# A change to a kernel

A Trainium2 kernel in raw Bass. Each change is traced through the code before it is run; then its result is given, and at the end why.

## The inputs

From the reference program:

~~~python
kernel_name = 'mk_xattn_ffn_d1_seqx_r8_d83af4'
~~~

The reference program's inputs, by name, type and shape:

~~~text
x: float32 [64, 64, 256]
ctx_2048: float32 [64, 64, 256]
mask_BxS2_ik0: int32 [64, 64]
L0_xattn_Wq: float32 [256, 256]
L0_xattn_bq: float32 [256]
L0_xattn_Wk: float32 [256, 256]
L0_xattn_bk: float32 [256]
L0_xattn_Wv: float32 [256, 256]
L0_xattn_bv: float32 [256]
L0_xattn_Wo: float32 [256, 256]
L0_xattn_bo: float32 [256]
L0_xattn_ln_gamma: float32 [256]
L0_xattn_ln_beta: float32 [256]
L0_xattn_residual_scale: float32 []
L0_ffn_norm_w: float32 [256]
L0_ffn_w_gv: float32 [2048, 256]
L0_ffn_w_out: float32 [256, 1024]
~~~

## The kernel

This version passes the check below. Parts that the changes do not touch are left out, as marked.

~~~python
from contextlib import ExitStack
import numpy as np
import concourse.bass as bass
from concourse import mybir
ALU = mybir.AluOpType
ACT = mybir.ActivationFunctionType
AX = mybir.AxisListType
F32 = mybir.dt.float32
BF16 = mybir.dt.bfloat16
F32R = mybir.dt.float32r
I32 = mybir.dt.int32
P = 128
BATCH, SEQ, D = 64, 64, 256
HEADS, HD = 16, 16
HIDDEN = 1024
TOKENS = BATCH * SEQ
GROUP = 512
GROUPS = TOKENS // GROUP
TILES = GROUP // P
KC = D // P
HC = HIDDEN // P
HPC = HEADS // KC
VS = HD + 1
EPS = 1e-5
QB = 127.0
SCORE_CLIP = 50.0
EXP_HIGH = float(np.exp(np.float64(SCORE_CLIP)))
EXP_LOW = float(np.exp(np.float64(-SCORE_CLIP)))
PROBS_EPS = 1e-8
ROUND = 1.5 * 2.0 ** 23
Z_TURN_AT = 5
SCORE_BANK = (0, 1, 2)
WEIGH_BANK = (1, 2, 0, 1)
X_BANK, AV_BANK, Q_BANK, O_BANK, K_BANK, V_BANK = (2, 0), (2, 0), (1, 1), (2, 0), (2, 0), (1, 2)
def nth(step, per_step, i):
    return step * per_step + i + 1
def build_program(nc, x, ctxT, maskT, wqT, wkT, wvT, woT, bqc, bkc, bvc, bo, gamma, beta, rscale,
                  norm_w, wgvT, woutT, ident, out):
    stack = ExitStack()
    with stack:
        def sb(name, shape, dtype=F32):
            return stack.enter_context(nc.sbuf_tensor(name, shape, dtype))
        def sem(name):
            return stack.enter_context(nc.semaphore(name))
        w_q, w_k, w_v, w_o = (sb(n, [P, KC, D]) for n in ("w_q", "w_k", "w_v", "w_o"))
        w_q2, w_k2, w_v2 = ([sb(f"{n}_{part}", [P, KC, D], F32R) for part in ("high", "low")] for n in ("w_q", "w_k", "w_v"))
        w_gv8 = sb("w_gv8", [P, KC, 2 * HIDDEN], BF16)
        w_out8 = sb("w_out8", [P, HC, D], BF16)
        wraw = sb("wraw", [P, KC, 2 * HIDDEN])
        wraw2 = sb("wraw2", [P, HC, D])
        eye = sb("eye", [P, P])
        eye16 = sb("eye16", [P, P], BF16)
        ones = sb("ones", [P, P])
        bq_c, bk_c, bv_c = (sb(n, [P, KC]) for n in ("bq_c", "bk_c", "bv_c"))
        bv_rep = sb("bv_rep", [P, KC, P])
        bo_b, gamma_b, beta_b, norm_b = (sb(n, [P, D]) for n in ("bo_b", "gamma_b", "beta_b", "norm_b"))
# ... lines 57 to 61 left out
        wsum = sb("wsum", [P, 2])
        wscale = sb("wscale", [P, 2])
# ... lines 64 to 72 left out
        xh = sb("xh", [P, TILES, D])
# ... lines 74 to 80 left out
        xhT = sb("xhT", [P, KC, GROUP])
        ctx_2 = [sb(f"ctx_{part}", [P, KC, GROUP], F32R) for part in ("high", "low")]
        xhT_2 = [sb(f"xhT_{part}", [P, KC, GROUP], F32R) for part in ("high", "low")]
        qT = sb("qT", [P, KC, GROUP])
# ... lines 85 to 124 left out
        hq = sb("hq", [P, 2])
        hd = sb("hd", [P, 2])
        ht = wraw[:, 1, :].rearrange("p (b n) -> p b n", b=2)
        h8 = sb("h8", [P, 2, HIDDEN], BF16)
        h8T = sb("h8T", [P, HC, P], BF16)
        y_t = wraw2[:, TILES:2 * TILES, :]
        bank = [stack.enter_context(nc.psum_tensor(f"bank{i}", [P, GROUP], F32)) for i in range(3)]
        gv_ps = stack.enter_context(nc.psum_tensor("gv_ps", [P, 2, 2, GROUP], F32))
        ffn_ps = stack.enter_context(nc.psum_tensor("ffn_ps", [P, GROUP], F32))
        ffn16 = ffn_ps[:, :].bitcast(BF16)
        loaded_proj, loaded_rest, loaded_wffn = sem("loaded_proj"), sem("loaded_rest"), sem("loaded_wffn")
        x_loaded, ctx_loaded, xb_loaded = sem("x_loaded"), sem("ctx_loaded"), sem("xb_loaded")
        chain = sem("chain")
        wsum_ready, wtot_ready, wround_ready, wtern_ready = (sem(n) for n in ("wsum_ready", "wtot_ready", "wround_ready", "wtern_ready"))
        bvrep_ready, wobv_ready = sem("bvrep_ready"), sem("wobv_ready")
        pool_set, qbd_zeroed, vbd_set, eye16_ready = sem("pool_set"), sem("qbd_zeroed"), sem("vbd_set"), sem("eye16_ready")
        stats1_done, mv1_done, ve1_done, rstd1_done = (sem(n) for n in ("stats1_done", "mv1_done", "ve1_done", "rstd1_done"))
        xb_ready, xh_ready, xT_ready, xT_copied = sem("xb_ready"), sem("xh_ready"), sem("xT_ready"), sem("xT_copied")
        w_split, ctx_high, ctx_split, x_high, x_split = (sem(n) for n in ("w_split", "ctx_high", "ctx_split", "x_high", "x_split"))
        w_high = sem("w_high")
        q_ready, q_copied = sem("q_ready"), sem("q_copied")
# ... lines 146 to 150 left out
        weighed, zr_ready, av_ready = sem("weighed"), sem("zr_ready"), sem("av_ready")
# ... lines 152 to 169 left out
        N_PROJ, N_REST = 6, 8
        block = stack.enter_context(nc.Block())
        def steps(eng, first_step, step):
            first_step()
            with eng.Fori(1, GROUPS - 2) as k:
                step(k, True, True, True, True)
            step(GROUPS - 2, True, True, True, False)
            step(GROUPS - 1, True, True, False, False)
            step(GROUPS, False, True, False, False)
        def starts(k):
            return isinstance(k, int) and k == 0
        def low_part(queue, whole, parts, c, done):
            queue.tensor_tensor(parts[1][:, c, :], whole[:, c, :], parts[0][:, c, :].bitcast(F32), ALU.subtract).then_inc(done, 1)
        @block.sync
        def _(sp):
            def load_x(k):
                sp.dma_start(x_t[:, :, :], x_v[k]).then_inc(x_loaded, 16)
            def load_xb(k):
                sp.dma_start(xb[:, :, :], x_v[k]).then_inc(xb_loaded, 16)
            def load_ctx(k):
                for c in range(KC):
                    sp.dma_start(ctx_t[:, c, :], ctx_v[:, c, k, :]).then_inc(ctx_loaded, 16)
            sp.sem_inc(stored, 16 * TILES)
            load_x(0)
            sp.dma_start(eye[:, :], ident).then_inc(loaded_proj, 16)
            sp.dma_start(w_q[:, :, :], wqT.rearrange("(c p) n -> p c n", p=P)).then_inc(loaded_proj, 16)
            sp.dma_start(bq_c[:, :], bqc).then_inc(loaded_proj, 16)
            sp.dma_start(bk_c[:, :], bkc).then_inc(loaded_proj, 16)
            sp.dma_start(w_k[:, :, :], wkT.rearrange("(c p) n -> p c n", p=P)).then_inc(loaded_proj, 16)
            load_ctx(0)
            sp.dma_start(w_v[:, :, :], wvT.rearrange("(c p) n -> p c n", p=P)).then_inc(loaded_proj, 16)
            sp.dma_start(wraw[:, :, :], wgvT.rearrange("(c p) n -> p c n", p=P)).then_inc(loaded_wffn, 16)
            sp.dma_start(wraw2[:, :, :], woutT.rearrange("(c p) n -> p c n", p=P)).then_inc(loaded_wffn, 16)
            sp.dma_start(mask_i[:, :], maskT).then_inc(loaded_rest, 16)
            sp.dma_start(w_o[:, :, :], woT.rearrange("(c p) n -> p c n", p=P)).then_inc(loaded_rest, 16)
# ... lines 205 to 211 left out
            def spread_q(k, c):
                sp.wait_ge(q_copied, nth(k, KC, c))
                if c == 0 and starts(k):
                    sp.wait_ge(qbd_zeroed, 1)
                elif c == 0:
                    sp.wait_ge(scores_ready, nth(k - 1, 8, 7))
                for h in range(HPC):
                    sp.dma_start(q_bd[HD * h:HD * h + HD, c, h, :],
                                 qT[HD * h:HD * h + HD, c, :]).then_inc(q_spread[c], 16)
            def store(k, t):
                sp.wait_ge(y_ready, nth(k, TILES, t))
                sp.dma_start(out_v[k - 1][:, t, :], y_t[:, t, :]).then_inc(stored, 16)
# ... lines 224 to 243 left out
        def _(pool):
            def stand():
                pool.sem_inc(stood_pool, 1)
# ... lines 247 to 255 left out
            def ahead_norm(k):
                pool.wait_ge(mv1_done, nth(k, TILES, TILES - 1))
                nc.gpsimd.tensor_tensor(ve1[:, :], mv1[:, :, 1], c_eps[:, :], ALU.add).then_inc(ve1_done, 1)
                pool.wait_ge(ve1_done, nth(k, 1, 0))
                nc.gpsimd.tensor_tensor(rstd1[:, :], ve1[:, :], c_roots[:, 0, :], ALU.pow).then_inc(rstd1_done, 1)
                pool.wait_ge(rstd1_done, nth(k, 2, 0))
                nc.gpsimd.tensor_tensor(m_rstd1[:, :], mv1[:, :, 0], rstd1[:, :], ALU.mult).then_inc(rstd1_done, 1)
                pool.wait_ge(rstd1_done, nth(k, 2, 1))
                nc.gpsimd.tensor_tensor(neg_m_rstd1[:, :], m_rstd1[:, :], c_neg[:, :], ALU.mult).then_inc(norm1_ready, 1)
            def feed_scales(k):
                tt = nc.gpsimd.tensor_tensor
                pool.wait_ge(zscale_done, nth(k, 2, 0))
                tt(cg[:, :], zd[:, :], cs[:, :], ALU.mult).then_inc(cg_ready, 1)
                pool.wait_ge(cg_ready, nth(k, 1, 0))
                tt(cg_inv[:, :], cg[:, :], c_neg[:, :], ALU.pow).then_inc(floor_done, 1)
                tt(cgo[:, :], cg[:, :], c_out[:, :], ALU.mult).then_inc(floor_done, 1)
                pool.wait_ge(floor_done, nth(k, 3, 1))
                tt(h_floor[:, :], cg_inv[:, :], c_eps[:, :], ALU.mult).then_inc(floor_done, 1)
            def down_scale(k, t):
                c = slice(t % 2, t % 2 + 1)
                pool.wait_ge(hscale_done, nth(k, 2 * TILES, 2 * t))
                nc.gpsimd.tensor_tensor(hd[:, c], hm[:, c], cgo[:, t:t + 1], ALU.mult).then_inc(hd_ready, 1)
            def tops(k):
                if not starts(k):
                    pool.wait_ge(probs_ready, nth(k - 1, 6, 5))
                    pool.wait_ge(last_probs_ready, nth(k - 1, 2, 1))
                stand()
                nc.gpsimd.tensor_copy(top[:, :], top_all[:, bass.ds(k * TILES, TILES)]).then_inc(top_ready, 1)
            def clip_last(k):
                pool.wait_ge(top_ready, nth(k, 1, 0))
                for c in range(KC):
                    pool.wait_ge(exp_done, nth(k, 8, 6 + c))
                    stand()
                    p = probs[:, c * HPC:(c + 1) * HPC, TILES - 1, :]
                    nc.gpsimd.tensor_scalar(p, p, top[:, TILES - 1:TILES], EXP_LOW, ALU.min, ALU.max).then_inc(last_probs_ready, 1)
            def split_ctx(k):
                pool.wait_ge(ctx_high, nth(k, KC, 1))
                for c in range(KC):
                    low_part(nc.gpsimd, ctx_t, ctx_2, c, ctx_split)
            def split_x(k):
                pool.wait_ge(x_high, nth(k, KC, 1))
                for c in range(KC):
                    low_part(nc.gpsimd, xhT, xhT_2, c, x_split)
            def residual(k):
                pool.wait_ge(xb_loaded, 16 * (k + 1))
                stand()
                for t in range(TILES):
                    ins = nc.gpsimd.tensor_tensor(xb[:, t, :], xb[:, t, :], beta_b[:, :], ALU.add)
                ins.then_inc(xb_ready, 1)
            def out_norm(k):
                pool.wait_ge(mv2_done, nth(k, TILES, TILES - 1))
                stand()
                nc.gpsimd.tensor_scalar(ve2[:, :], mv2[:, :, 1], rs2[:, 0:1], EPS, ALU.mult, ALU.add).then_inc(ve2_done, 1)
                pool.wait_ge(ve2_done, nth(k, 1, 0))
                nc.gpsimd.tensor_tensor(rstd2[:, :], ve2[:, :], c_roots[:, 0, :], ALU.pow).then_inc(rstd2_ready, 1)
            def feed_norm(k):
                tt = nc.gpsimd.tensor_tensor
                pool.wait_ge(mv3_done, nth(k - 1, TILES, TILES - 1))
                stand()
                nc.gpsimd.tensor_scalar(sq3[:, 0, :], mv3[:, :, 1], 1.0, EPS, ALU.mult, ALU.add).then_inc(sq3_done, 1)
                for i in (1, 2):
                    nc.gpsimd.tensor_scalar(sq3[:, i, :], mv3[:, :, 1], 1.0 + EPS, EPS * EPS, ALU.mult, ALU.add).then_inc(sq3_done, 1)
                pool.wait_ge(sq3_done, nth(k - 1, 3, 2))
                tt(root3[:, :, :], sq3[:, :, :], c_roots[:, :, :], ALU.pow).then_inc(root3_done, 1)
# ... lines 320 to 322 left out
                tt(z_floor[:, :], root3[:, 2, :], c_epsq[:, :], ALU.mult)
                tt(cs[:, :], root3[:, 1, :], c_gv[:, :], ALU.mult).then_inc(norm3_ready, 1)
                tt(one_r1[:, :], root3[:, 0, :], ones[:, 0:TILES], ALU.add).then_inc(res_scale_ready, 1)
                tt(m_r1[:, :], root3[:, 0, :], mv3[:, :, 0], ALU.mult).then_inc(res_scale_ready, 1)
                pool.wait_ge(res_scale_ready, nth(k - 1, 3, 1))
                tt(neg_m_r1[:, :], m_r1[:, :], c_neg[:, :], ALU.mult).then_inc(res_scale_ready, 1)
            ahead_norm(0)
            nc.gpsimd.memset(q_bd[:, :, :, :], 0.0).then_inc(qbd_zeroed, 1)
# ... lines 331 to 356 left out
                    residual(k)
                if feed:
                    down_scale(k, 2)
                    down_scale(k, 3)
                if attend:
                    out_norm(k)
            def first_step():
                pool.wait_ge(bounds_ready, 1)
                tops(0)
                split_ctx(1)
                split_x(1)
                residual(0)
                ahead_norm(2)
                out_norm(0)
            steps(pool, first_step, step)
        @block.tensor
        def _(pe):
            for done, n in ((z8T_ready, 1), (gv_ready, 16), (h8T_ready, TILES), (y_ps_ready, TILES)):
                pe.sem_inc(done, n)
            def output_bias():
                pe.wait_ge(bvrep_ready, 1)
                for c in range(KC):
                    mm = nc.tensor.matmul(ffn_ps[:, 0:D], bv_rep[:, c, :], w_o[:, c, :], start=c == 0, stop=c == KC - 1)
                mm.then_inc(wobv_ready, 1)
            def weight_sums():
                pe.wait_ge(wsum_ready, 2)
                nc.tensor.matmul(gv_ps[:, 0, 0, 0:2], ones[:, :], wsum[:, :], start=True, stop=True).then_inc(wtot_ready, 1)
            def x_turn(k, c):
                if not starts(k):
                    pe.wait_ge(exp_done, nth(k - 1, 8, 5 + c))
                for t in range(TILES):
                    if c == 0:
                        pe.wait_ge(xh_ready, nth(k, TILES, t))
                    mm = nc.tensor.transpose(bank[X_BANK[c]][:, t * P:(t + 1) * P], xh[:, t, c * P:(c + 1) * P], eye[:, :])
                mm.then_inc(xT_ready, 1)
            def three_passes(where, still, moving, split=None):
                passes = [(i, a, b) for a, b in ((0, 0), (1, 0), (0, 1)) for i in range(KC)]
                for n, (i, a, b) in enumerate(passes):
                    if split is not None and b == 1:
                        pe.wait_ge(split, i + 1)
                    mm = nc.tensor.matmul(where, still(a, i), moving(b, i), start=n == 0, stop=n == len(passes) - 1)
                return mm
            def project(c, w, src, where, done, split=None):
                three_passes(where[:, :], lambda a, i: w[a][:, i, c * P:(c + 1) * P], lambda b, i: src[b][:, i, :], split).then_inc(done, 1)
            def q_project(k, c):
                if c == 0 and not starts(k):
                    pe.wait_ge(x_split, nth(k, KC, 1))
                if not starts(k) and c == 0:
                    pe.wait_ge(av_ready, nth(k - 1, TILES, 3))
                elif c == 1:
                    pe.wait_ge(q_copied, nth(k, KC, 0))
                if starts(k) and c == 0:
                    pe.wait_ge(x_high, KC)
                project(c, w_q2, xhT_2, bank[Q_BANK[c]], q_ready, x_split if starts(k) and c == 0 else None)
            def k_project(k, c):
                if c == 0:
                    pe.wait_ge(ctx_split, nth(k, KC, 1))
                if not starts(k):
                    pe.wait_ge(d_ready, nth(k - 1, TILES, 2 * c + 1))
                project(c, w_k2, ctx_2, bank[K_BANK[c]], k_ready)
            def v_project(k, half):
                if half == 1:
                    pe.wait_ge(k_copied, nth(k, KC, 0))
                else:
                    pe.wait_ge(q_copied, nth(k, KC, 1))
                for j in range(2):
                    t = 2 * half + j
                    mm = three_passes(bank[V_BANK[half]][:, j * D:(j + 1) * D],
                                      lambda a, i: ctx_2[a][:, i, t * P:(t + 1) * P], lambda b, i: w_v2[b][:, i, :])
                mm.then_inc(v_ready, 1)
            def scores(k, u):
                t, c = divmod(u, KC)
                if u == 0:
                    pe.wait_ge(k_copied, nth(k, KC, 1))
                if u < KC:
                    pe.wait_ge(q_spread[c], 16 * HPC * (k + 1))
                if u in (1, 2):
                    pe.wait_ge(v_copied, nth(k, 2, u - 1))
                if u >= 3:
                    pe.wait_ge(exp_done, nth(k, 8, u - 3))
                for e in range(2):
                    s = 2 * t + e
                    mm = nc.tensor.matmul(bank[SCORE_BANK[u % 3]][e * SEQ:(e + 1) * SEQ, :], kT[:, c, s * SEQ:(s + 1) * SEQ],
                                          q_bd[:, c, :, s * SEQ:(s + 1) * SEQ], start=True, stop=True)
                mm.then_inc(scores_ready, 1)
            def weigh(k, t, ahead):
                if t < 3:
                    pe.wait_ge(probs_ready, nth(k, 6, 2 * t + 1))
                else:
                    pe.wait_ge(last_probs_ready, nth(k, 2, 1))
                if t == 0:
                    pe.wait_ge(exp_done, nth(k, 8, 7))
                elif t < 3 and ahead:
                    pe.wait_ge(xT_copied, nth(k + 1, KC, t - 1))
                elif t == 3:
                    pe.wait_ge(av_ready, nth(k, TILES, 0))
                if t == 0:
                    pe.wait_ge(v_copied, nth(k, 2, 1))
                where = bank[WEIGH_BANK[t]][:, 0:2 * HPC * VS].rearrange("p (e h j) -> p e h j", e=2, h=HPC)
                for h in range(HPC):
                    for c in range(KC):
                        for half in range(2):
                            row = c * SEQ + half * 32
                            mm = nc.tensor.matmul(where[row:row + 32, :, h, :],
                                                  probs[:, c * HPC + h, t, half * 32:half * 32 + 32],
                                                  v_bd[:, t, c * HPC + h, :], start=True, stop=True, tile_position=(0, row))
                mm.then_inc(weighed, 1)
            def av_turn(k, half):
                pe.wait_ge(av_ready, nth(k, TILES, 2 * half + 1))
                for j in range(2):
                    t = 2 * half + j
                    for e in range(2):
                        where = bank[AV_BANK[half]][:, j * D:(j + 1) * D].rearrange("p (c e s) -> p e c s", c=KC, e=2)
                        mm = nc.tensor.transpose(where[:, e], av[:, t, e * HPC:(e + 1) * HPC, :].rearrange("p h d -> p (h d)"), eye[:, :])
                mm.then_inc(avT_ready, 1)
            def o_project(k, half):
                pe.wait_ge(avT_copied, nth(k, 2, half))
                for j in range(2):
                    t = 2 * half + j
                    for c in range(KC):
                        mm = nc.tensor.matmul(bank[O_BANK[half]][:, j * D:(j + 1) * D], avT[:, t, c, :], w_o[:, c, :],
                                              start=c == 0, stop=c == KC - 1)
                mm.then_inc(o_ready, 1)
            def z_turn(k):
                if isinstance(k, int) and k == 1 or not isinstance(k, int):
                    pe.wait_ge(wtern_ready, 3)
                    pe.wait_ge(eye16_ready, 1)
                pe.wait_ge(y_ready, nth(k - 1, TILES, TILES - 1))
                for c in range(KC):
                    for t in range(TILES):
                        if c == 0:
                            pe.wait_ge(z8_ready, nth(k, TILES, t))
                        mm = nc.tensor.transpose(ffn16[:, c * GROUP + t * P:c * GROUP + (t + 1) * P],
                                                 z8[:, t, c * P:(c + 1) * P], eye16[:, :])
                mm.then_inc(z8T_ready, 1)
            def gate_value(k, t):
                for half in range(2):
                    if t == 0 and half == 0:
                        pe.wait_ge(z8T_copied, nth(k, 1, 0))
                    n = 2 * t + half - 2
                    pe.wait_ge(h_ready, nth(k, 8, n) if n >= 0 else nth(k - 1, 8, 8 + n))
                    for part in (1, 0):
                        at = part * HIDDEN + half * GROUP
                        for i in range(KC):
                            mm = nc.tensor.matmul(gv_ps[:, half, part, :], z8T[:, i, t * P:(t + 1) * P],
                                                  w_gv8[:, i, at:at + GROUP], start=i == 0, stop=i == KC - 1)
                        mm.then_inc(gv_ready, 1)
            def h_turn(k, t):
                pe.wait_ge(h8_ready, nth(k, TILES, t))
                if t > 0:
                    pe.wait_ge(y_ready, nth(k, TILES, t - 1))
                for i in range(HC):
                    mm = nc.tensor.transpose(ffn16[:, i * P:(i + 1) * P], h8[:, t % 2, i * P:(i + 1) * P], eye16[:, :])
                mm.then_inc(h8T_ready, 1)
            def down(k, t):
                pe.wait_ge(h8T_copied, nth(k, TILES, t))
                for i in range(HC):
                    mm = nc.tensor.matmul(ffn_ps[:, 0:D], h8T[:, i, :], w_out8[:, i, :], start=i == 0, stop=i == HC - 1)
                mm.then_inc(y_ps_ready, 1)
            def step(k, attend, feed, ahead, far):
                for u in range(8):
# ... lines 518 to 560 left out
                if feed:
                    h_turn(k, 3)
                if ahead:
                    v_project(k + 1, 0)
                if feed:
                    down(k, 3)
                if ahead:
                    v_project(k + 1, 1)
            pe.wait_ge(loaded_proj, 16 * N_PROJ)
            for c in range(2):
                x_turn(0, c)
            pe.wait_ge(w_split, 3 * KC)
            q_project(0, 0)
            k_project(0, 0)
            q_project(0, 1)
            k_project(0, 1)
            v_project(0, 0)
            v_project(0, 1)
            output_bias()
            def first_step():
                for u in range(8):
                    scores(0, u)
                    if u == 2:
                        weight_sums()
                x_turn(1, 0)
                x_turn(1, 1)
                for t in range(TILES):
                    weigh(0, t, True)
                for half in range(2):
                    av_turn(0, half)
                for half in range(2):
                    o_project(0, half)
                for todo in (k_project, q_project, v_project):
                    for c in range(2):
                        todo(1, c)
            steps(pe, first_step, step)
        @block.scalar
        def _(act):
            act.sem_inc(silu_ready, 8)
            act.sem_inc(ht_ready, TILES)
            act.sem_inc(z8T_copied, 1)
            act.sem_inc(h8T_copied, TILES)
            act.sem_inc(res_ready, TILES)
            def load_table(func):
                nc.scalar.activation(warm[:, :], ones[:, 0:1], func).then_inc(table_ready, 1)
            def x_norm(k, tiles):
                if tiles[0] == 0:
                    act.wait_ge(norm1_ready, nth(k, 1, 0))
                    if not starts(k):
                        act.wait_ge(xT_ready, nth(k - 1, KC, 1))
                for t in tiles:
                    nc.scalar.activation(xh[:, t, :], x_t[:, t, :], ACT.Identity, scale=rstd1[:, t:t + 1],
                                         bias=neg_m_rstd1[:, t:t + 1]).then_inc(xh_ready, 1)
            def x_evac(k, c):
                act.wait_ge(xT_ready, nth(k, KC, c))
                if c == 0 and not starts(k):
                    act.wait_ge(x_split, nth(k - 1, KC, 1))
                nc.scalar.activation(xhT[:, c, :], bank[X_BANK[c]][:, :], ACT.Copy).then_inc(xT_copied, 1)
            def x_highs(k):
                if not starts(k):
                    act.wait_ge(q_ready, nth(k - 1, KC, 1))
                for c in range(KC):
                    act.wait_ge(xT_copied, nth(k, KC, c))
                    nc.scalar.activation(xhT_2[0][:, c, :], xhT[:, c, :], ACT.Copy).then_inc(x_high, 1)
            def ctx_highs(k):
                act.wait_ge(ctx_loaded, 16 * KC * (k + 1))
                if not starts(k):
                    act.wait_ge(v_ready, nth(k - 1, 2, 1))
                for c in range(KC):
                    nc.scalar.activation(ctx_2[0][:, c, :], ctx_t[:, c, :], ACT.Copy).then_inc(ctx_high, 1)
            def q_evac(k, c):
                act.wait_ge(q_ready, nth(k, KC, c))
                if not starts(k):
                    act.wait_ge(q_spread[c], 16 * HPC * k)
                nc.scalar.activation(qT[:, c, :], bank[Q_BANK[c]][:, :], ACT.Identity, bias=bq_c[:, c:c + 1]).then_inc(q_copied, 1)
            def k_evac(k, c):
                act.wait_ge(k_ready, nth(k, KC, c))
                if c == 0 and not starts(k):
                    act.wait_ge(scores_ready, nth(k - 1, 8, 7))
                nc.scalar.activation(kT[:, c, :], bank[K_BANK[c]][:, :], ACT.Identity, bias=bk_c[:, c:c + 1]).then_inc(k_copied, 1)
            def v_evac(k, half):
                act.wait_ge(v_ready, nth(k, 2, half))
                if half == 0 and not starts(k):
                    act.wait_ge(weighed, nth(k - 1, TILES, 3))
                elif half == 0:
                    act.wait_ge(vbd_set, 3)
                for e in range(2):
                    ins = nc.scalar.activation(
                        v_bd[e * SEQ:(e + 1) * SEQ, 2 * half:2 * half + 2, :, e * VS:e * VS + HD],
                        bank[V_BANK[half]][e * SEQ:(e + 1) * SEQ, :].rearrange("p (j h d) -> p j h d", j=2, d=HD), ACT.Copy)
                ins.then_inc(v_copied, 1)
            def exps(k, u):
                t, c = divmod(u, KC)
                act.wait_ge(scores_ready, nth(k, 8, u))
                if c == 0 and not starts(k):
                    act.wait_ge(weighed, nth(k - 1, TILES, t))
                nc.scalar.activation(probs[:, c * HPC:(c + 1) * HPC, t, :],
                                     bank[SCORE_BANK[u % 3]][:, :].rearrange("p (h s) -> p h s", s=SEQ),
                                     ACT.Exp, scale=HD ** -0.5).then_inc(exp_done, 1)
            def z_evac(k):
                act.wait_ge(z8T_ready, nth(k, 1, 0))
                act.wait_ge(gv_ready, nth(k - 1, 16, 15))
                nc.scalar.activation(z8T[:, :, :].rearrange("p c n -> p (c n)"), ffn16, ACT.Copy).then_inc(z8T_copied, 1)
            def weight_ints(part):
                act.wait_ge(wround_ready, part + 1)
                raw, to = ((wraw2[:, :, :], w_out8[:, :, :]), (wraw[:, 0, :], w_gv8[:, 0, :]), (wraw[:, 1, :], w_gv8[:, 1, :]))[part]
                nc.scalar.activation(to, raw, ACT.Copy, bias=-ROUND).then_inc(wtern_ready, 1)
            def residual(k, t):
                if t == 0:
                    act.wait_ge(res_scale_ready, nth(k - 1, 3, 2))
                    act.wait_ge(y_ready, nth(k - 1, TILES, TILES - 1))
                nc.scalar.activation(res_t[:, t, :], x1[:, t, :], ACT.Identity, scale=one_r1[:, t:t + 1],
                                     bias=neg_m_r1[:, t:t + 1]).then_inc(res_ready, 1)
            def silu(k, t):
                for half in range(2):
                    n = 2 * t + half
                    act.wait_ge(gv_ready, nth(k, 16, 2 * n))
                    if n == 0:
                        act.wait_ge(cg_ready, nth(k, 1, 0))
                    act.wait_ge(h_ready, nth(k, 8, n - 2) if n >= 2 else nth(k - 1, 8, 6 + n))
                    nc.scalar.activation(sg[:, half, :], gv_ps[:, half, 1, :], ACT.Silu, scale=cg[:, t:t + 1]).then_inc(silu_ready, 1)
            def h_quant(k, t):
                act.wait_ge(hscale_done, nth(k, 2 * TILES, 2 * t + 1))
                act.wait_ge(h8_ready, nth(k, TILES, t - 2) if t >= 2 else nth(k - 1, TILES, 2 + t))
                nc.scalar.activation(ht[:, t % 2, :], h_t[:, t % 2, :, :].rearrange("p a b -> p (a b)"), ACT.Copy,
                                     bias=ROUND, scale=hq[:, t % 2:t % 2 + 1]).then_inc(ht_ready, 1)
            def h_evac(k, t):
                act.wait_ge(h8T_ready, nth(k, TILES, t))
                nc.scalar.activation(h8T[:, :, :].rearrange("p c n -> p (c n)"), ffn16, ACT.Copy).then_inc(h8T_copied, 1)
            def av_evac(k, half):
                act.wait_ge(avT_ready, nth(k, 2, half))
                if half == 0 and not starts(k):
                    act.wait_ge(o_ready, nth(k - 1, 2, 1))
                nc.scalar.activation(avT[:, 2 * half:2 * half + 2, :, :].rearrange("p t c n -> p (t c n)"),
                                     bank[AV_BANK[half]][:, :], ACT.Copy).then_inc(avT_copied, 1)
            def step(k, attend, feed, ahead, far):
                for u in range(8):
# ... lines 698 to 744 left out
                if feed:
                    h_evac(k, 3)
                if far:
                    x_norm(k + 2, (2, 3))
                if ahead:
                    v_evac(k + 1, 0)
                    v_evac(k + 1, 1)
            x_norm(0, range(TILES))
            for c in range(KC):
                x_evac(0, c)
            x_highs(0)
            ctx_highs(0)
            act.wait_ge(loaded_proj, 16 * N_PROJ)
            q_evac(0, 0)
            k_evac(0, 0)
            q_evac(0, 1)
            x_norm(1, range(TILES))
            k_evac(0, 1)
            v_evac(0, 0)
            v_evac(0, 1)
            def first_step():
                for u in range(8):
                    exps(0, u)
                    if u == 2:
                        ctx_highs(1)
                x_evac(1, 0)
                x_evac(1, 1)
                x_highs(1)
                av_evac(0, 0)
                av_evac(0, 1)
                weight_ints(0)
                k_evac(1, 0)
                k_evac(1, 1)
                weight_ints(1)
                q_evac(1, 0)
                q_evac(1, 1)
                x_norm(2, range(TILES))
                v_evac(1, 0)
                v_evac(1, 1)
                weight_ints(2)
            steps(act, first_step, step)
        @block.vector
        def _(dve):
            n_chain = 0
            def link(ins):
                nonlocal n_chain
                ins.then_inc(chain, 1)
                n_chain += 1
                dve.wait_ge(chain, n_chain)
            def stand():
                dve.sem_inc(stood_dve, 1)
            def aggregate(k, stat, mv, done, aggregated):
                dve.wait_ge(done, nth(k, TILES, TILES - 1))
                stand()
                for t in range(TILES):
                    nc.vector.bn_aggr(mv[:, t, :], stat[:, t, :]).then_inc(aggregated, 1)
            def ahead_stats(k):
                dve.wait_ge(x_loaded, 16 * (k + 1))
                for t in range(TILES):
                    nc.vector.bn_stats(stat1[:, t, :], x_t[:, t, :]).then_inc(stats1_done, 1)
                aggregate(k, stat1, mv1, stats1_done, mv1_done)
            def weight_magnitudes():
                dve.wait_ge(loaded_wffn, 32)
                for i, raw in enumerate((wraw, wraw2)):
                    nc.vector.tensor_reduce(wsum[:, i:i + 1], raw[:, :, :], AX.XY, ALU.add,
                                            apply_absolute_value=True).then_inc(wsum_ready, 1)
            def weight_scales():
                dve.wait_ge(wtot_ready, 1)
                for i, n in enumerate((2 * HIDDEN * D, HIDDEN * D)):
                    link(nc.vector.tensor_scalar(wscale[:, i:i + 1], gv_ps[:, 0, 0, i:i + 1], 1.0 / n, EPS, ALU.mult, ALU.max))
                link(nc.vector.reciprocal(winv[:, :], wscale[:, :]))
                for i, c in enumerate((c_gv, c_out)):
                    nc.vector.tensor_scalar(c[:, :], ones[:, 0:TILES], wscale[:, i:i + 1], None, ALU.mult).then_inc(means_ready, 1)
            def weight_quant(part):
                raw, i = ((wraw2[:, :, :], 1), (wraw[:, 0, :], 0), (wraw[:, 1, :], 0))[part]
                link(nc.vector.tensor_scalar(raw, raw, winv[:, i:i + 1], 1.0, ALU.mult, ALU.min))
                nc.vector.tensor_scalar(raw, raw, -1.0, ROUND, ALU.max, ALU.add).then_inc(wround_ready, 1)
            def clip(k, units):
                dve.wait_ge(top_ready, nth(k, 1, 0))
                for u in units:
                    t, c = divmod(u, KC)
                    dve.wait_ge(exp_done, nth(k, 8, u))
                    p = probs[:, c * HPC:(c + 1) * HPC, t, :]
                    nc.vector.tensor_scalar(p, p, top[:, t:t + 1], EXP_LOW, ALU.min, ALU.max).then_inc(
                        probs_ready if u < 6 else last_probs_ready, 1)
            def normalise(k, t):
                w = bank[WEIGH_BANK[t]][:, 0:HPC * 2 * VS].rearrange("p (g j) -> p g j", j=VS)
                dve.wait_ge(weighed, nth(k, TILES, t))
                nc.vector.reciprocal(zr[:, t, :], w[:, :, HD]).then_inc(zr_ready, 1)
                dve.wait_ge(zr_ready, nth(k, TILES, t))
                if t == 0 and not starts(k):
                    dve.wait_ge(avT_ready, nth(k - 1, 2, 1))
                nc.vector.scalar_tensor_tensor(
                    out=av[:, t, :, :], in0=w[:, :, 0:HD], scalar=1.0 / (1.0 + PROBS_EPS),
                    in1=zr[:, t, :].unsqueeze(2).broadcast_to([P, 2 * HPC, HD]),
                    op0=ALU.mult, op1=ALU.mult).then_inc(av_ready, 1)
            def attend_out(k):
                for t in range(TILES):
                    dve.wait_ge(o_ready, nth(k, 2, t // 2))
                    nc.vector.tensor_tensor(d_t[:, t, :], bank[O_BANK[t // 2]][:, (t % 2) * D:(t % 2 + 1) * D],
                                            bo_b[:, :], ALU.add).then_inc(d_ready, 1)
            def attend_stats(k):
                for t in range(TILES):
                    dve.wait_ge(d_ready, nth(k, TILES, t))
                    nc.vector.bn_stats(stat2[:, t, :], d_t[:, t, :]).then_inc(stats2_done, 1)
            def attend_centre(k):
                aggregate(k, stat2, mv2, stats2_done, mv2_done)
                dve.wait_ge(mv2_done, nth(k, TILES, TILES - 1))
                for t in range(TILES):
                    nc.vector.scalar_tensor_tensor(out=dg[:, t, :], in0=d_t[:, t, :], scalar=mv2[:, t, 0:1],
                                                   in1=gamma_b[:, :], op0=ALU.subtract, op1=ALU.mult).then_inc(dg_ready, 1)
            def attend_residual(k):
                dve.wait_ge(rstd2_ready, nth(k, 1, 0))
                dve.wait_ge(xb_ready, nth(k, 1, 0))
                dve.wait_ge(res_ready, nth(k, TILES, TILES - 1))
                for t in range(TILES):
                    dve.wait_ge(dg_ready, nth(k, TILES, t))
                    nc.vector.scalar_tensor_tensor(out=x1[:, t, :], in0=dg[:, t, :], scalar=rstd2[:, t:t + 1],
                                                   in1=xb[:, t, :], op0=ALU.mult, op1=ALU.add).then_inc(x1_ready, 1)
                for t in range(TILES):
                    dve.wait_ge(x1_ready, nth(k, TILES, t))
                    nc.vector.bn_stats(stat3[:, t, :], x1[:, t, :]).then_inc(stats3_done, 1)
                aggregate(k, stat3, mv3, stats3_done, mv3_done)
            def feed_scale(k):
                dve.wait_ge(mv3_done, nth(k, TILES, TILES - 1))
                for t in range(TILES):
                    nc.vector.scalar_tensor_tensor(out=z_t[:, t, :], in0=x1[:, t, :], scalar=mv3[:, t, 0:1],
                                                   in1=norm_b[:, :], op0=ALU.subtract, op1=ALU.mult).then_inc(z_ready, 1)
                for t in range(TILES):
                    dve.wait_ge(z_ready, nth(k, TILES, t))
                    ins = nc.vector.tensor_reduce(zmax[:, t:t + 1], z_t[:, t, :], AX.X, ALU.max, apply_absolute_value=True)
                ins.then_inc(zmax_ready, 1)
            def feed_quant(k):
# ... lines 878 to 881 left out
                nc.vector.scalar_tensor_tensor(out=zd[:, :], in0=zmax[:, :], scalar=1.0 / QB, in1=z_floor[:, :],
                                               op0=ALU.mult, op1=ALU.max).then_inc(zscale_done, 1)
                dve.wait_ge(zscale_done, nth(k, 2, 0))
                nc.vector.reciprocal(zq[:, :], zd[:, :]).then_inc(zscale_done, 1)
                dve.wait_ge(zscale_done, nth(k, 2, 1))
                for t in range(TILES):
                    nc.vector.tensor_scalar(zt[:, t, :], z_t[:, t, :], zq[:, t:t + 1], ROUND, ALU.mult, ALU.add).then_inc(zt_ready, 1)
                dve.wait_ge(z8T_ready, nth(k - 1, 1, 0))
                for t in range(TILES):
                    dve.wait_ge(zt_ready, nth(k, TILES, t))
                    nc.vector.tensor_scalar(z8[:, t, :], zt[:, t, :], ROUND, None, ALU.subtract).then_inc(z8_ready, 1)
            def hidden(k, t):
                b = t % 2
# ... lines 895 to 910 left out
            def h_round(k, t):
                dve.wait_ge(ht_ready, nth(k, TILES, t))
                dve.wait_ge(h8T_ready, nth(k, TILES, t - 2) if t >= 2 else nth(k - 1, TILES, 2 + t))
                nc.vector.tensor_scalar(h8[:, t % 2, :], ht[:, t % 2, :], ROUND, None, ALU.subtract).then_inc(h8_ready, 1)
            def feed_out(k, t):
                dve.wait_ge(y_ps_ready, nth(k, TILES, t))
                dve.wait_ge(hd_ready, nth(k, TILES, t))
                dve.wait_ge(res_ready, nth(k, TILES, t))
                if t == 0:
                    dve.wait_ge(stored, 16 * TILES * k)
                nc.vector.scalar_tensor_tensor(out=y_t[:, t, :], in0=ffn_ps[:, 0:D], scalar=hd[:, t % 2:t % 2 + 1],
                                               in1=res_t[:, t, :], op0=ALU.mult, op1=ALU.add).then_inc(y_ready, 1)
            def step(k, attend, feed, ahead, far):
                if feed:
# ... lines 925 to 972 left out
            for c in range(KC):
                dve.wait_ge(x_high, c + 1)
                low_part(nc.vector, xhT, xhT_2, c, x_split)
            for c in range(KC):
# ... lines 977 to 981 left out
            link(nc.vector.tensor_scalar(rs[:, :], rs[:, :], 0.0, 0.3, ALU.max, ALU.min))
            nc.vector.tensor_scalar(rs2[:, :], rs[:, :], rs[:, 0:1], None, ALU.mult).then_inc(chain, 1)
            nc.vector.tensor_scalar(gamma_b[:, :], gamma_b[:, :], rs[:, 0:1], None, ALU.mult).then_inc(chain, 1)
            nc.vector.tensor_scalar(mask_f[:, :], mask_i[:, :], 0.5, None, ALU.is_gt).then_inc(chain, 1)
            n_chain += 3
            dve.wait_ge(chain, n_chain)
            nc.vector.tensor_scalar(top_all[:, :], mask_f[:, :], EXP_HIGH - EXP_LOW, EXP_LOW, ALU.mult, ALU.add).then_inc(bounds_ready, 1)
            for c in range(KC):
                ins = nc.vector.tensor_scalar(bv_rep[:, c, :], ones[:, :], bv_c[:, c:c + 1], None, ALU.mult)
            ins.then_inc(bvrep_ready, 1)
            nc.vector.tensor_copy(eye16[:, :], eye[:, :]).then_inc(eye16_ready, 1)
            weight_magnitudes()
            def first_step():
                clip(0, range(3))
                weight_scales()
                weight_quant(0)
                clip(0, range(3, 8))
                for t in range(TILES):
                    normalise(0, t)
                ahead_stats(2)
                weight_quant(1)
                dve.wait_ge(wobv_ready, 1)
                link(nc.vector.tensor_tensor(bo_b[:, :], ffn_ps[:, 0:D], bo_b[:, :], ALU.add))
                attend_out(0)
                attend_stats(0)
                attend_centre(0)
                weight_quant(2)
                attend_residual(0)
                feed_scale(0)
            steps(dve, first_step, step)
def kernel(x, ctx_2048, mask_BxS2_ik0, L0_xattn_Wq, L0_xattn_bq, L0_xattn_Wk, L0_xattn_bk, L0_xattn_Wv,
           L0_xattn_bv, L0_xattn_Wo, L0_xattn_bo, L0_xattn_ln_gamma, L0_xattn_ln_beta,
# ... lines 1014 to 1016 left out
    def arr(a):
        return np.ascontiguousarray(np.asarray(a))
    def chunks(v):
        return arr(np.asarray(v).reshape(KC, P).T)
# ... lines 1021 to 1034 left out
    args = [nc.dram_tensor(n, a.shape, mybir.dt.from_np(a.dtype), kind="ExternalInput").ap() for n, a in arrays.items()]
    out = nc.dram_tensor("y_out", (TOKENS, D), F32, kind="ExternalOutput").ap()
# ... lines 1037 to 1040 left out
~~~

## The check

Each version is built for the chip and then run in the instruction-level simulator with its race detector on. The run must end, and the outputs must be finite and agree with the reference within bounds. A version can fail by a data race, a semaphore race, a deadlock, NaN or inf, wrong values, a read of memory that it has not written, or a refusal by the build. The simulator fills memory that was never written with NaN and refuses most reads of bytes that still belong to an earlier tile. The race detector takes semaphore waits and drains, with what follows from them, as order. Queue order serves between TensorE's matmuls and transposes, except in the row-tile case below; on another engine it does not order a compute instruction's write after an earlier compute instruction's read, whatever the distance. It also counts as data races, when nothing orders them, two engines on one PSUM bank and 32-partition quadrant, reads included; two matmuls from different row tiles of one tiling mode into one bank and quadrant; and two Pool instructions in which different Q7 cores both read or both write the same 16 partitions, the cores being counted from each operand's start partition. A wait on an engine's compute instruction covers its earlier compute instructions. Most reads of SBUF or PSUM bytes last written under another tensor's name are refused, padding included.

## Change 1, to the kernel above

~~~diff
--- before.py
+++ after.py
@@ -131,6 +131,8 @@
         bank = [stack.enter_context(nc.psum_tensor(f"bank{i}", [P, GROUP], F32)) for i in range(3)]
         gv_ps = stack.enter_context(nc.psum_tensor("gv_ps", [P, 2, 2, GROUP], F32))
         ffn_ps = stack.enter_context(nc.psum_tensor("ffn_ps", [P, GROUP], F32))
+        x_early = [[gv_ps[:, i, c, :] for c in range(KC)] for i in (0, 1)]
+        q_early = [[gv_ps[:, i, c, :] for c in range(KC)] for i in (1, 0)]
         ffn16 = ffn_ps[:, :].bitcast(BF16)
         loaded_proj, loaded_rest, loaded_wffn = sem("loaded_proj"), sem("loaded_rest"), sem("loaded_wffn")
         x_loaded, ctx_loaded, xb_loaded = sem("x_loaded"), sem("ctx_loaded"), sem("xb_loaded")
@@ -363,8 +365,8 @@
             def first_step():
                 pool.wait_ge(bounds_ready, 1)
                 tops(0)
+                split_x(1)
                 split_ctx(1)
-                split_x(1)
                 residual(0)
                 ahead_norm(2)
                 out_norm(0)
@@ -380,14 +382,15 @@
                 mm.then_inc(wobv_ready, 1)
             def weight_sums():
                 pe.wait_ge(wsum_ready, 2)
-                nc.tensor.matmul(gv_ps[:, 0, 0, 0:2], ones[:, :], wsum[:, :], start=True, stop=True).then_inc(wtot_ready, 1)
-            def x_turn(k, c):
-                if not starts(k):
+                nc.tensor.matmul(ffn_ps[:, D:D + 2], ones[:, :], wsum[:, :], start=True, stop=True).then_inc(wtot_ready, 1)
+            def x_turn(k, c, where=None):
+                if where is None:
+                    where = bank[X_BANK[c]]
                     pe.wait_ge(exp_done, nth(k - 1, 8, 5 + c))
                 for t in range(TILES):
                     if c == 0:
                         pe.wait_ge(xh_ready, nth(k, TILES, t))
-                    mm = nc.tensor.transpose(bank[X_BANK[c]][:, t * P:(t + 1) * P], xh[:, t, c * P:(c + 1) * P], eye[:, :])
+                    mm = nc.tensor.transpose(where[:, t * P:(t + 1) * P], xh[:, t, c * P:(c + 1) * P], eye[:, :])
                 mm.then_inc(xT_ready, 1)
             def three_passes(where, still, moving, split=None):
                 passes = [(i, a, b) for a, b in ((0, 0), (1, 0), (0, 1)) for i in range(KC)]
@@ -398,16 +401,18 @@
                 return mm
             def project(c, w, src, where, done, split=None):
                 three_passes(where[:, :], lambda a, i: w[a][:, i, c * P:(c + 1) * P], lambda b, i: src[b][:, i, :], split).then_inc(done, 1)
-            def q_project(k, c):
-                if c == 0 and not starts(k):
+            def q_project(k, c, where=None):
+                if starts(k):
+                    pe.wait_ge(x_high, KC)
+                else:
                     pe.wait_ge(x_split, nth(k, KC, 1))
-                if not starts(k) and c == 0:
-                    pe.wait_ge(av_ready, nth(k - 1, TILES, 3))
-                elif c == 1:
-                    pe.wait_ge(q_copied, nth(k, KC, 0))
-                if starts(k) and c == 0:
-                    pe.wait_ge(x_high, KC)
-                project(c, w_q2, xhT_2, bank[Q_BANK[c]], q_ready, x_split if starts(k) and c == 0 else None)
+                if where is None:
+                    where = bank[Q_BANK[c]]
+                    if c == 0:
+                        pe.wait_ge(av_ready, nth(k - 1, TILES, 3))
+                    else:
+                        pe.wait_ge(q_copied, nth(k, KC, 0))
+                project(c, w_q2, xhT_2, where, q_ready, x_split if starts(k) else None)
             def k_project(k, c):
                 if c == 0:
                     pe.wait_ge(ctx_split, nth(k, KC, 1))
@@ -419,6 +424,8 @@
                     pe.wait_ge(k_copied, nth(k, KC, 0))
                 else:
                     pe.wait_ge(q_copied, nth(k, KC, 1))
+                    if not starts(k):
+                        pe.wait_ge(av_ready, nth(k - 1, TILES, 3))
                 for j in range(2):
                     t = 2 * half + j
                     mm = three_passes(bank[V_BANK[half]][:, j * D:(j + 1) * D],
@@ -567,30 +574,33 @@
                 if ahead:
                     v_project(k + 1, 1)
             pe.wait_ge(loaded_proj, 16 * N_PROJ)
-            for c in range(2):
-                x_turn(0, c)
+            for c in range(KC):
+                x_turn(0, c, x_early[0][c])
             pe.wait_ge(w_split, 3 * KC)
-            q_project(0, 0)
+            q_project(0, 0, q_early[0][0])
+            q_project(0, 1, q_early[0][1])
             k_project(0, 0)
-            q_project(0, 1)
             k_project(0, 1)
             v_project(0, 0)
             v_project(0, 1)
-            output_bias()
+            for c in range(KC):
+                x_turn(1, c, x_early[1][c])
             def first_step():
                 for u in range(8):
                     scores(0, u)
                     if u == 2:
                         weight_sums()
-                x_turn(1, 0)
-                x_turn(1, 1)
-                for t in range(TILES):
-                    weigh(0, t, True)
+                    if u == 3:
+                        output_bias()
+                for c in range(KC):
+                    q_project(1, c, q_early[1][c])
+                for t in range(TILES):
+                    weigh(0, t, False)
                 for half in range(2):
                     av_turn(0, half)
                 for half in range(2):
                     o_project(0, half)
-                for todo in (k_project, q_project, v_project):
+                for todo in (k_project, v_project):
                     for c in range(2):
                         todo(1, c)
             steps(pe, first_step, step)
@@ -611,11 +621,11 @@
                 for t in tiles:
                     nc.scalar.activation(xh[:, t, :], x_t[:, t, :], ACT.Identity, scale=rstd1[:, t:t + 1],
                                          bias=neg_m_rstd1[:, t:t + 1]).then_inc(xh_ready, 1)
-            def x_evac(k, c):
+            def x_evac(k, c, where=None):
                 act.wait_ge(xT_ready, nth(k, KC, c))
                 if c == 0 and not starts(k):
                     act.wait_ge(x_split, nth(k - 1, KC, 1))
-                nc.scalar.activation(xhT[:, c, :], bank[X_BANK[c]][:, :], ACT.Copy).then_inc(xT_copied, 1)
+                nc.scalar.activation(xhT[:, c, :], (bank[X_BANK[c]] if where is None else where)[:, :], ACT.Copy).then_inc(xT_copied, 1)
             def x_highs(k):
                 if not starts(k):
                     act.wait_ge(q_ready, nth(k - 1, KC, 1))
@@ -628,11 +638,11 @@
                     act.wait_ge(v_ready, nth(k - 1, 2, 1))
                 for c in range(KC):
                     nc.scalar.activation(ctx_2[0][:, c, :], ctx_t[:, c, :], ACT.Copy).then_inc(ctx_high, 1)
-            def q_evac(k, c):
+            def q_evac(k, c, where=None):
                 act.wait_ge(q_ready, nth(k, KC, c))
                 if not starts(k):
                     act.wait_ge(q_spread[c], 16 * HPC * k)
-                nc.scalar.activation(qT[:, c, :], bank[Q_BANK[c]][:, :], ACT.Identity, bias=bq_c[:, c:c + 1]).then_inc(q_copied, 1)
+                nc.scalar.activation(qT[:, c, :], (bank[Q_BANK[c]] if where is None else where)[:, :], ACT.Identity, bias=bq_c[:, c:c + 1]).then_inc(q_copied, 1)
             def k_evac(k, c):
                 act.wait_ge(k_ready, nth(k, KC, c))
                 if c == 0 and not starts(k):
@@ -661,6 +671,9 @@
                 act.wait_ge(z8T_ready, nth(k, 1, 0))
                 act.wait_ge(gv_ready, nth(k - 1, 16, 15))
                 nc.scalar.activation(z8T[:, :, :].rearrange("p c n -> p (c n)"), ffn16, ACT.Copy).then_inc(z8T_copied, 1)
+            def weight_magnitudes():
+                act.wait_ge(loaded_wffn, 32)
+                nc.scalar.activation(w_gv8[:, :, :], wraw[:, :, :], ACT.Abs, accum_out=wsum[:, 0:1]).then_inc(wsum_ready, 1)
             def weight_ints(part):
                 act.wait_ge(wround_ready, part + 1)
                 raw, to = ((wraw2[:, :, :], w_out8[:, :, :]), (wraw[:, 0, :], w_gv8[:, 0, :]), (wraw[:, 1, :], w_gv8[:, 1, :]))[part]
@@ -751,36 +764,38 @@
                     v_evac(k + 1, 1)
             x_norm(0, range(TILES))
             for c in range(KC):
-                x_evac(0, c)
+                x_evac(0, c, x_early[0][c])
             x_highs(0)
             ctx_highs(0)
             act.wait_ge(loaded_proj, 16 * N_PROJ)
-            q_evac(0, 0)
+            for c in range(KC):
+                q_evac(0, c, q_early[0][c])
             k_evac(0, 0)
-            q_evac(0, 1)
-            x_norm(1, range(TILES))
             k_evac(0, 1)
+            weight_magnitudes()
             v_evac(0, 0)
             v_evac(0, 1)
+            x_norm(1, range(TILES))
             def first_step():
                 for u in range(8):
                     exps(0, u)
-                    if u == 2:
+                    if u in (0, 1):
+                        x_evac(1, u, x_early[1][u])
+                    if u == 1:
+                        x_highs(1)
+                    if u == 3:
                         ctx_highs(1)
-                x_evac(1, 0)
-                x_evac(1, 1)
-                x_highs(1)
+                for c in range(KC):
+                    q_evac(1, c, q_early[1][c])
+                weight_ints(0)
                 av_evac(0, 0)
                 av_evac(0, 1)
-                weight_ints(0)
+                weight_ints(1)
                 k_evac(1, 0)
                 k_evac(1, 1)
-                weight_ints(1)
-                q_evac(1, 0)
-                q_evac(1, 1)
-                x_norm(2, range(TILES))
                 v_evac(1, 0)
                 v_evac(1, 1)
+                x_norm(2, range(TILES))
                 weight_ints(2)
             steps(act, first_step, step)
         @block.vector
@@ -805,13 +820,12 @@
                 aggregate(k, stat1, mv1, stats1_done, mv1_done)
             def weight_magnitudes():
                 dve.wait_ge(loaded_wffn, 32)
-                for i, raw in enumerate((wraw, wraw2)):
-                    nc.vector.tensor_reduce(wsum[:, i:i + 1], raw[:, :, :], AX.XY, ALU.add,
-                                            apply_absolute_value=True).then_inc(wsum_ready, 1)
+                nc.vector.tensor_reduce(wsum[:, 1:2], wraw2[:, :, :], AX.XY, ALU.add,
+                                        apply_absolute_value=True).then_inc(wsum_ready, 1)
             def weight_scales():
                 dve.wait_ge(wtot_ready, 1)
                 for i, n in enumerate((2 * HIDDEN * D, HIDDEN * D)):
-                    link(nc.vector.tensor_scalar(wscale[:, i:i + 1], gv_ps[:, 0, 0, i:i + 1], 1.0 / n, EPS, ALU.mult, ALU.max))
+                    link(nc.vector.tensor_scalar(wscale[:, i:i + 1], ffn_ps[:, D + i:D + i + 1], 1.0 / n, EPS, ALU.mult, ALU.max))
                 link(nc.vector.reciprocal(winv[:, :], wscale[:, :]))
                 for i, c in enumerate((c_gv, c_out)):
                     nc.vector.tensor_scalar(c[:, :], ones[:, 0:TILES], wscale[:, i:i + 1], None, ALU.mult).then_inc(means_ready, 1)
~~~

### Trace

1. Hunks in order.
- PSUM views: `x_early[0]` and `q_early[1]` are `gv_ps[:, 0, c, :]`; `x_early[1]` and `q_early[0]` are `gv_ps[:, 1, c, :]`. Each view is 512 fp32, one bank. Name them G00, G01, G10, G11. No new space.
- Pool `first_step`: `split_x(1)` now precedes `split_ctx(1)`.
- PE `weight_sums` writes `ffn_ps[:, D:D + 2]`; `x_turn` takes `where` and skips the `exp_done` wait when given one.
- `q_project` takes `where`; the bank waits (`av_ready`, `q_copied`) apply only without it.
- `v_project` half 0 gains an `av_ready` wait for k > 0.
- PE order: x_turn(0) into G0c, q(0) into G1c, k, v, x_turn(1) into G1c; in `first_step`, `weight_sums` at u == 2, `output_bias` at u == 3, q(1) into G0c, `weigh(0, t, False)`.
- ACT `x_evac`, `q_evac` take `where`; new ACT `weight_magnitudes` writes `w_gv8` and `wsum[:, 0:1]`; ACT order changed.
- DVE `weight_magnitudes` keeps only `wsum[:, 1:2]`; `weight_scales` reads `ffn_ps[:, D + i:D + i + 1]`.

2. The bank of `ffn_ps`. It is `[P, GROUP]` fp32, 2 KiB per partition, exactly one bank. Accesses in the first step, DVE's later read for `bo_b` behind `wobv_ready` aside:
- PE `weight_sums`, after scores(0, 2): columns 256..257, all 128 partitions, `then_inc(wtot_ready, 1)`.
- DVE `weight_scales`: `dve.wait_ge(wtot_ready, 1)`, then reads column 256, links, reads column 257.
- PE `output_bias`, after scores(0, 3): two matmuls into `ffn_ps[:, 0:D]`, all partitions.
Before the change the sums sat in `gv_ps` and `output_bias` ran before `first_step`, so the two never shared a bank.

3. Is `output_bias` ordered with the DVE reads? PE waits between `weight_sums` and `output_bias`: scores(0, 3) has u = 3, so not `u == 0`, not `u < KC`, not in (1, 2); only `pe.wait_ge(exp_done, nth(0, 8, 0))` = 1. That increment comes from ACT exps(0, 0), which waited on `scores_ready` 1 and nothing of DVE's `first_step`. Then `pe.wait_ge(bvrep_ready, 1)`, incremented by DVE in the prologue, before `weight_magnitudes()` and long before `weight_scales`. So the matmuls do not follow the reads.
The other direction: DVE before the reads has `clip(0, range(3))`, waiting `top_ready` 1 and `exp_done` 1, 2, 3, then `wtot_ready` 1. `exp_done` 3 follows exps(0, 2), whose ACT history holds `scores_ready` 3, `xT_ready` 4 and `q_ready` 2: all PE work issued before `weight_sums`. `wtot_ready` covers `weight_sums` itself and nothing later. `wobv_ready`, the increment on `output_bias` itself, is awaited by DVE after `normalise`, `ahead_stats(2)` and `weight_quant(1)`, well after `weight_scales`. So the reads do not follow the matmuls either.
Columns 0..255 and 256..257 are disjoint, but the Trainium skill, page "PSUM — Partial Sum Buffer", states that two engines on one bank and quadrant collide even at disjoint columns, and the check counts that as a race. PE write against DVE read of `ffn_ps`, all four quadrants, no order: a data race by the printed lines, on every schedule.

4. Does the run reach that point? ACT prologue: x_norm(0), x_evac(0, 0..1) on `xT_ready` 1, 2, x_highs(0), ctx_highs(0), q_evac on `q_ready` 1, 2, k_evac, `weight_magnitudes`, v_evac, x_norm(1). PE: q(0, c) needs `x_high` 2 and `x_split` 1, 2 from DVE's prologue; v(0, 0) needs `q_copied` 2; v(0, 1) needs `k_copied` 1; x_turn(1, 0) needs `xh_ready` 5..8 from x_norm(1), which needs `xT_ready` 2 and `norm1_ready` 2. ACT's v_evac needs `v_ready` 1, 2, issued before x_turn(1). No cycle among these. The producer of `norm1_ready` 2 and DVE lines 925 to 981 are partly left out. `wsum_ready` 2 is one ACT and one DVE increment, both in prologues; the full count covers both.

5. G1c reuse. q(0, c) writes G1c, q_evac(0, c) reads it, x_turn(1, c) overwrites it without the `exp_done` wait. v(0, 0) earlier on PE waits `q_copied` ≥ nth(0, 2, 1) = 2, and `xh_ready` 5 also follows both q_evacs on ACT. Closed. In the prologue, transposes into G01 run beside x_evac of G00: different banks.

6. G0c reuse. x_evac(0, c) reads G0c; q(1, c) overwrites it. `x_high` 2 follows `xT_copied` 2, awaited in q(0). q(1) waits `x_split` nth(1, 2, 1) = 4, from Pool `split_x(1)` on `x_high` 4, from x_highs(1) at u == 1. Pool first needs `bounds_ready` and tops(0), both independent of PE's first step. `xhT` and `xhT_2` overwrites are guarded by `x_split` 2 and `q_ready` 2. The later `gate_value(1, …)` writes into `gv_ps` come after v(1, 0), which waits `q_copied` 4; that covers q_evac(1) and the earlier x_evac(1). The `step` bodies are partly left out.

7. `bank[...]` in the prologue. k(0, 0) writes bank 2, k(0, 1) bank 0, v(0, 0) bank 1, v(0, 1) bank 2 after `k_copied` 1. scores(0, 0) writes bank 0 after `k_copied` 2; u = 1, 2 wait `v_copied` 1, 2. All closed.

8. `weigh(0, t, False)` drops the `xT_copied` waits. t = 0 waits `exp_done` 8, covering the reads of banks 0, 1, 2 by exps; x_turn(1) no longer uses these banks. t = 3 reuses bank 1 after `av_ready` 1. v(1, 0) into bank 1 now waits `av_ready` 4, replacing the wait q(1, 0) used to carry.

9. New ACT `weight_magnitudes`. It reads `wraw` after `loaded_wffn` 32, writes `w_gv8` (bf16, 2 × 2048, same shape) and `wsum[:, 0:1]`. DVE's in-place `weight_quant` on `wraw` follows `wtot_ready`, which follows `wsum_ready` 2. `weight_ints(1)` and `(2)` rewrite `w_gv8` after `wround_ready` 2, 3, downstream of the same chain. The page "ScalarE activation tables: per-element evaluation and per-set limits" says the accumulator adds the fp32 results along the free dimension, so the bf16 output does not spoil the sum. Operands are SBUF, legal for ACT; builder checks on `accum_out` are unseen.

10. After the finding. `output_bias` with `start=True` clears bits of the bank, not data, so columns 256..257 keep their values. q_evac(1, c) waits `q_spread[c]` 128 before overwriting `qT`. x_norm(2) writes `xh` after `xT_ready` 4.

11. Weighing. The `gv_ps` reuses and the reordered waits close. The one open fault is step 3: `output_bias` writing the `ffn_ps` bank while `weight_scales` reads it, with no semaphore path either way. It is certain from printed lines and ranks above a possible build refusal of the `accum_out` activation or a hang in unseen lines. The forecast is a data race, a PSUM bank conflict in the first step.

Verdict before the run: it fails with a data race (chance of passing: 5 in 100).

### Result

The version failed with a data race.

~~~text
PsumBankConflict: PSUM bank conflict (core 0): DVE READ(ffn_ps) and the earlier PE WRITE(ffn_ps) both use PSUM bank 7, partitions 0-31, and nothing orders them: the earlier instruction is PE instruction #75 and engine DVE is only synchronized with PE instructions through #71.
Prior Instruction I-731 :  PE Matmult out=[dt.float32@ffn_ps_set:[[512, 128], [1, 256]]] in=[dt.float32@w_o_set+256:[[512, 128], [1, 256]], dt.float32@bv_rep_set+128:[[256, 128], [1, 128]]] start_tensor_calc=False stop_tensor_calc=True tile_size=(128, 128) tile_position=(0, 0)  update:S[wobv_ready]++1
Current Instruction I-2904 : DVE TensorScalarPtr wait:S[wtot_ready]>=1 out=[dt.float32@wscale_set:[[2, 128], [1, 1]]] in=[dt.float32@ffn_ps_set+256:[[512, 128], [1, 1]], 0.0000019073486328125, 0.00001] op0=AluOpType.mult reverse0=False op1=AluOpType.max reverse1=False apply_transpose=False is_tensor_scalar_addr=False is_scalar_tensor_tensor=False is_tensor_tensor_scan=False negate_second_output=False  update:S[chain]++1
~~~

## Trying a fix

Step 3 found this. PE #71 is `weight_sums`, as far as `wtot_ready` reaches; #75 (I-731) is the second `output_bias` matmul, behind two scores matmuls; I-2904 reads column 256 of `ffn_ps`. Issuing `output_bias` just before `weight_sums` lets the existing wait cover both.

~~~diff
--- before.py
+++ after.py
@@ -590,7 +590,6 @@
                     scores(0, u)
                     if u == 2:
+                        output_bias()
                         weight_sums()
-                    if u == 3:
-                        output_bias()
                 for c in range(KC):
                     q_project(1, c, q_early[1][c])
~~~

Queue order puts the bias matmuls ahead of `weight_sums`, so DVE's wait for `wtot_ready` covers every PE write to the bank before either column is read. The later `start=True` clears bits only, and the finished bias sums stay. `bvrep_ready` comes from DVE before its `wsum_ready` increment, so no new cycle arises. What remains is a fault that the early stop hid, in the `accum_out` sum or in left-out steps; passing is likely. Chance of passing: 83 in 100.

The patched version passed the check.

The run confirms that the race is gone and that no second fault hid behind it; the patched version was not run on a chip. The patch cures the fault and gives up only the place of `output_bias` behind `scores(0, 3)`. A PE wait for `wround_ready` 1 before `output_bias` would keep that place (not run). "every PE write to the bank" is too wide: `z_turn(1)` writes there later, behind other waits.

## Why change 1 failed

The rule comes from the Trainium skill, page "PSUM — Partial Sum Buffer": two engines on one bank and quadrant collide, disjoint columns included. In the original kernel the sums lay in `gv_ps`, another bank, and `output_bias` stood ahead of `weight_sums` in PE's queue.

By that page a chip would be harmed whenever the accesses overlap: a collision error and, mostly, wrong data read, here the sums behind the weight scales (not run).

The trace in hindsight. Step 3 decided it, building on the one-bank size in step 2; both hold. The results settle two doubts: the build accepted the ACT `accum_out` activation that step 9 left to unseen builder checks, and the run reached the first step without the hang that step 4 could not exclude. Steps 4 and 6 rested partly on left-out lines (the producer of `norm1_ready` 2, the DVE prologue, the `step` bodies); the patched version leaves those reuses of `gv_ps` unchanged and passes the check. The trace named no second fault, and the passing run showed none.

To carry over. When a change moves a small PSUM result into spare columns of a bank that another matmul also writes, or moves that matmul later, check that each PE write to that bank and quadrant is ordered with the read, either by the reading engine's wait or by a PE wait for the read. A wait that covers only the write of the columns read is not enough.
